# A change to a kernel

A Trainium2 kernel in raw Bass. Each change is traced through the code before it is run; then its result is given, and at the end why.

## The inputs

The reference program's inputs, by name, type and shape:

~~~text
x: float32 [8, 256, 128]
ctx_1024: float32 [8, 256, 128]
g_xattn: float32 [2]
g_ffn: float32 [2]
L0_xattn_Wq: float32 [128, 128]
L0_xattn_bq: float32 [128]
L0_xattn_Wk: float32 [128, 128]
L0_xattn_bk: float32 [128]
L0_xattn_Wv: float32 [128, 128]
L0_xattn_bv: float32 [128]
L0_xattn_Wo: float32 [128, 128]
L0_xattn_bo: float32 [128]
L0_ffn_integration_weight: float32 [128]
L0_ffn_mu: float32 [128]
L0_ffn_router_w1: float32 [128, 32]
L0_ffn_router_b1: float32 [32]
L0_ffn_router_w2: float32 [32, 8]
L0_ffn_router_b2: float32 [8]
L0_ffn_halt_w1: float32 [128, 32]
L0_ffn_halt_b1: float32 [32]
L0_ffn_halt_w2: float32 [32, 1]
L0_ffn_halt_b2: float32 [1]
L0_ffn_expert_w1: float32 [8, 256, 64]
L0_ffn_expert_b1: float32 [8, 64]
L0_ffn_expert_w2: float32 [8, 64, 384]
L0_ffn_expert_b2: float32 [8, 384]
L0_ffn_shared_w1: float32 [256, 64]
L0_ffn_shared_b1: float32 [64]
L0_ffn_shared_w2: float32 [64, 384]
L0_ffn_shared_b2: float32 [384]
L0_ffn_shared_weight: float32 []
L0_ffn_refine_w1: float32 [128, 256]
L0_ffn_refine_b1: float32 [256]
L0_ffn_refine_w2: float32 [256, 128]
L0_ffn_refine_b2: float32 [128]
L1_ffn_Wr: float32 [128, 8]
L1_ffn_br: float32 [8]
L1_ffn_W1: float32 [8, 128, 512]
L1_ffn_b1: float32 [8, 512]
L1_ffn_W2: float32 [8, 128, 512]
L1_ffn_b2: float32 [8, 512]
L1_ffn_W3: float32 [8, 512, 128]
L1_ffn_b3: float32 [8, 128]
~~~

## The kernel

This version passes the check below. Parts that the changes do not touch are left out, as marked.

~~~python
from contextlib import ExitStack
import concourse.bass as bass
from concourse import mybir
F32 = mybir.dt.float32
F32R = mybir.dt.float32r
BF16 = mybir.dt.bfloat16
U32 = mybir.dt.uint32
U16 = mybir.dt.uint16
I32 = mybir.dt.int32
F8 = mybir.dt.float8e4
ALU = mybir.AluOpType
ACT = mybir.ActivationFunctionType
AX = mybir.AxisListType
B, S, D = 8, 256, 128
T = B * S
P = 128
NT = T // P
CH = 512
NC = T // CH
TC = CH // P
BC = CH // S
H, HD = 16, 8
PAIRS = H // 2
GROUPS = H // 4
PAIR_AFTER = (0, 2, 4, 6, 8, 10, 12, 14)
MAXIMA_AFTER = (1, 9)
LEAD = PAIRS + 4
ROWS = 6 * HD
EPS = 1e-5
E = 8
HID = 64
DT = 0.1
FF = 512
MT = FF // P
ONE_BF16 = 0x3F80
CAP = 40.0
REGION = T
BLOCKS = (2 * T + E * (P - 1)) // P
SLOTS = (E - 1) * REGION + BLOCKS * P
ROW = D + 2
WCOLS = 2 * FF + MT * D + 2 * MT
B1_AT, B2_AT, W3_AT = 2 * FF, 2 * FF + MT, 2 * FF + 2 * MT
W_BUFS, X_BUFS = 4, 8
AHEAD = 3
GR = 2 * TC
class Chain:
    def __init__(self, engine, semaphore):
        self.engine, self.semaphore, self.n = engine, semaphore, 0
    def then(self, instruction):
        instruction.then_inc(self.semaphore, 1)
        self.n += 1
    def wait(self):
        self.engine.wait_ge(self.semaphore, self.n)
def flamingo(nc, a, out):
    ctx = ExitStack()
    with ctx:
        def sb(name, shape, dt=F32):
            return ctx.enter_context(nc.sbuf_tensor(name, shape, dt))
        def sem(name):
            return ctx.enter_context(nc.semaphore(name))
        x = sb("x", [P, NT, D])
        xn = sb("xn", [P, NT, D])
        xT = sb("xT", [P, T])
        ident = sb("ident", [P, P])
        identb = sb("identb", [P, P], BF16)
        stats = sb("stats", [P, NT, 6])
        meanvar = sb("meanvar", [P, NT, 2])
        rstd = sb("rstd", [P, NT])
        minus_half = sb("minus_half", [P, NT])
        gates = sb("gates", [P, 4])
        tg = sb("tg", [P, 4])
        rw1 = sb("rw1", [P, 32])
        rw2 = sb("rw2", [32, E])
        rb1 = sb("rb1", [32, 1])
        rb2 = sb("rb2", [P, E])
        ew1 = sb("ew1", [P, 2, E * HID])
        eb1 = sb("eb1", [P, 4])
        ew2 = sb("ew2", [P, 4, 3 * D])
        eb2 = sb("eb2", [P, 3 * D])
        choice_rows = sb("choice_rows", [P, 6])
        eb2_parts = sb("eb2_parts", [P, 2, 3 * D], BF16)
        eb2_rows = sb("eb2_rows", [P, 2, 3 * D], BF16)
# ... lines 83 to 97 left out
        def sa(name, shape, dt=F32):
            return stage_a.enter_context(nc.sbuf_tensor(name, shape, dt))
# ... lines 100 to 108 left out
        rest = sa("rest", [P, 2, CH])
        parts = sa("parts", [P, NC, 2, 3, CH], BF16)
        qs = sa("qs", [P, PAIRS, T], BF16)
        ks = sa("ks", [P, PAIRS, T], BF16)
        v_all = xT[:].rearrange("p (t h d) -> p t h d", h=H, d=HD)
        v_aug = sa("v_aug", [P, BC, 2, H, 32])
        probs = sa("probs", [P, 2, 4, 2, S])
        negmax = sa("negmax", [P, PAIRS, 2, 2])
        max_parts = sa("max_parts", [P, 2, 2, 2, 2, 4], BF16)
        maxT = sa("maxT", [16, 2, S], BF16)
        sumsT = sa("sumsT", [P, CH // 32, 32])
        recip = sa("recip", [P, CH // 32, 2])
# ... lines 121 to 124 left out
        def sm(name, shape, dt=F32):
            return stage_b.enter_context(nc.sbuf_tensor(name, shape, dt))
# ... lines 127 to 154 left out
        def sc(name, shape, dt=F32):
            return stage_c.enter_context(nc.sbuf_tensor(name, shape, dt))
# ... lines 157 to 168 left out
        before, ones = route_b[:, 0:P], route_b[:, P:2 * P]
# ... lines 170 to 208 left out
        stacked = nc.dram_tensor("stacked", [2, D, 6, T], BF16).ap()
        sorted_x = nc.dram_tensor("sorted_x", [SLOTS, ROW], F32).ap()
        sorted_y = nc.dram_tensor("sorted_y", [2 * T + SLOTS, D], F32).ap()
        psum = ctx.enter_context(nc.psum_tensor("psum", [P, 8, CH], F32))
        bank = [psum[:, i, :] for i in range(8)]
# ... lines 214 to 217 left out
        for b in range(B):
            for h in range(H):
                slots.append(("head", b, h))
                if h in MAXIMA_AFTER and b + 1 < B:
                    slots.append(("max", b + 1, MAXIMA_AFTER.index(h)))
        slot_of = {what: n for n, what in enumerate(slots)}
# ... lines 224 to 237 left out
        v_ready = sem("v_ready")
        parts_ready = sem("parts_ready")
        stacked_out = [sem(f"stacked_out{c}") for c in range(NC)]
        stacks_in = [sem(f"stacks_in{c}") for c in range(NC)]
        key_ones = sem("key_ones")
        v_aug_ready = sem("v_aug_ready")
        s1_ready = sem("s1_ready")
        max_done = sem("max_done")
        max_parts_ready = sem("max_parts_ready")
        max_rows_in = [sem(f"max_rows_in{half}") for half in range(2)]
# ... lines 248 to 251 left out
        y_psum = sem("y_psum")
        x1_ready = sem("x1_ready")
        dve_step = sem("dve_step")
        pool_step = sem("pool_step")
# ... lines 256 to 332 left out
        N_CONSTS = 9
        N_WEIGHTS = 23
        N_SMALL2 = 8
        block = ctx.enter_context(nc.Block())
        def chunk(c):
            return slice(c * CH, (c + 1) * CH)
        ROUTE_AT = (5, 7)
        RANK_AT = NT * E
        TOTAL_AT = RANK_AT + NC * GR * E
        READS = tuple((step, c) for c in range(NC) for step in ("choose", "slots"))
        def gate_use(it, c):
            return (4 + 3 * it) * c + 4 * NC * it
        @block.sync
        def _(sp):
            xv = a["x"].rearrange("(t p) f -> p t f", p=P)
            sp.dma_start(x[:, 0:TC, :], xv[:, 0:TC, :]).then_inc(x_in[0], 16)
            for dst, src in ((ident, a["ident"]), (wqT, a["wqT"]), (wkT, a["wkT"]), (wvT, a["wvT"])):
                sp.dma_start(dst[:], src).then_inc(consts_in, 16)
            sp.dma_start(ctxT[:], a["ctxT"]).then_inc(ctx_in, 16)
            for c in range(1, NC):
                sp.dma_start(x[:, c * TC:(c + 1) * TC, :], xv[:, c * TC:(c + 1) * TC, :]).then_inc(x_in[c], 16)
            for dst, src in ((rw1, "rw1"), (rw2, "rw2"), (rb1, "rb1"), (ew1, "ew1"), (eb1, "eb1"), (ew2, "ew2"), (eb2, "eb2"),
                             (choice_rows, "choice_rows"), (sw1, "sw1"), (sb1, "sb1"), (sw2, "sw2"), (sb2, "sb2"), (hw2, "hw2"),
                             (mu, "mu"), (iota24, "iota24"), (fw1, "fw1"), (fb1, "fb1"), (fw2, "fw2")):
                sp.dma_start(dst[:], a[src]).then_inc(weights_in, 16)
            for dst, src in ((rb2, "rb2"), (hb2, "hb2"), (iw, "iw"), (fb2, "fb2")):
                sp.dma_start(dst[:], a[src].partition_broadcast(P)).then_inc(weights_in, 16)
            sp.dma_start(shared_w[:, 0:1], a["shared_w"].partition_broadcast(P)).then_inc(weights_in, 16)
            for h in range(2):
                sp.dma_start(ks[64 * h + ROWS:64 * h + ROWS + 2, :, :].bitcast(U16), a["key_ones"].rearrange("r (p n) -> r p n", p=PAIRS)).then_inc(key_ones, 16)
            def stack_out(c):
                sp.wait_ge(parts_ready, c + 1)
                pc = parts[:, c]
                for s, r0, r1, lo in ((0, 0, 3, 0), (0, 3, 4, 2), (0, 4, 6, 1)):
                    sp.dma_start(stacked[s, :, r0:r1, chunk(c)], pc[:, s, lo:lo + r1 - r0, :]).then_inc(stacked_out[c], 16)
                for r0, r1, part in ((0, 3, 2), (3, 5, 1), (5, 6, 0)):
                    sp.dma_start(stacked[1, :, r0:r1, chunk(c)],
                                 pc[:, 1, part:part + 1, :].to_broadcast([P, r1 - r0, CH])).then_inc(stacked_out[c], 16)
            def stack_in(c):
                sp.wait_ge(stacked_out[c], 96)
                for h in range(2):
                    rows = slice(64 * h, 64 * h + ROWS)
                    view = stacked.rearrange("s (p a d) r n -> s a (d r) p n", a=2, d=HD)
                    sp.dma_start(qs[rows, :, chunk(c)], view[0, h, :, :, chunk(c)]).then_inc(stacks_in[c], 16)
                    sp.dma_start(ks[rows, :, chunk(c)], view[1, h, :, :, chunk(c)]).then_inc(stacks_in[c], 16)
            def place_maxima(b, half):
                sp.wait_ge(exp_done, slot_of["max", b, half] + 1)
                for h in range(2):
                    for r in range(2):
                        row = 64 * h + ROWS + r
                        sp.dma_start(qs[row:row + 1, 4 * half:4 * half + 4, b * S:(b + 1) * S],
                                     maxT[8 * h + 4 * r:8 * h + 4 * r + 4, half, :]).then_inc(max_rows_in[half], 16)
# ... lines 385 to 398 left out
            for b in range(3, B):
                place_maxima(b, 0)
                place_maxima(b, 1)
            sp.wait_ge(x1_ready, B)
            sp.dma_start(choice_sel.bitcast(U16), a["choice_sel"]).then_inc(selectors_in, 16)
            sp.dma_start(weight_sel, a["weight_sel"]).then_inc(selectors_in, 16)
# ... lines 405 to 409 left out
            for c in range(NC):
                sp.dma_start(ctxm[:, c * TC:(c + 1) * TC, :], cv[:, c * TC:(c + 1) * TC, :]).then_inc(ctx2_in, 16)
            for dst, src in ((wr[:], a["wr"]), (br[:], a["br"].partition_broadcast(P)), (b3[:], a["b3"]), (iota8[:], a["iota8"]),
                             (route_f[:], a["route_f"]), (route_b[:].bitcast(U16), a["route_b"]), (seen[:, 0, :].bitcast(U16), a["seen0"]),
                             (xp[:, :, :, D:D + 1].rearrange("p t k o -> p (t k) o").bitcast(U32), a["home"])):
                sp.dma_start(dst, src, allow_slow_non_contiguous=True).then_inc(small2_in, 16)
            sp.wait_ge(table_ready, 1)
            def load_weights(j):
                expert = sp.value_load(table[0:1, j, 0:1], min_val=0, max_val=E - 1)
                w = a["wall"][bass.ds(expert, 1)].rearrange("o p n -> (o p) n")
                if j >= W_BUFS:
                    sp.wait_ge(gated_ready, MT * (j - W_BUFS + 1))
                sp.dma_start(wb[:, j % W_BUFS, 0:W3_AT], w[:, 0:W3_AT]).then_inc(w_in[j % W_BUFS], 16)
                if j >= W_BUFS:
                    sp.wait_ge(down_psum, j - W_BUFS + 1)
                sp.dma_start(wb[:, j % W_BUFS, W3_AT:], w[:, W3_AT:]).then_inc(w3_in[j % W_BUFS], 16)
            def load_rows(j):
                start = sp.value_load(table[0:1, j, 1:2], min_val=0, max_val=SLOTS - P)
                if j >= X_BUFS:
                    sp.wait_ge(yb_out[j % X_BUFS], 16 * (j // X_BUFS))
                sp.dma_start(xb[:, j % X_BUFS, :], sorted_x[bass.ds(start, P), :]).then_inc(xb_in[j % X_BUFS], 16)
# ... lines 431 to 453 left out
        def _(pool):
            steps = Chain(pool, pool_step)
            steps.then(nc.gpsimd.memset(minus_half[:], -0.5))
            def rstd_of_chunk(norm, c):
                pool.wait_ge(stats_ready, NC * norm + c + 1)
                r = rstd[:, c * TC:(c + 1) * TC]
                steps.then(nc.gpsimd.tensor_scalar(r, meanvar[:, c * TC:(c + 1) * TC, 1], EPS, None, ALU.add))
                steps.wait()
                nc.gpsimd.tensor_tensor(r, r, minus_half[:, 0:TC], ALU.pow).then_inc(rstd_ready, 1)
            def rstd_of(norm):
                for c in range(NC):
                    rstd_of_chunk(norm, c)
            def rstd_of_first():
                for c in range(NC):
                    rstd_of_chunk(0, c)
# ... lines 469 to 475 left out
            def add_output_bias():
                pool.wait_ge(bo_gated, 1)
                pool.wait_ge(parts_ready, NC)
                for c in range(NC):
                    pool.wait_ge(xn_ready, c + 1)
                    xc = x[:, c * TC:(c + 1) * TC, :]
                    nc.gpsimd.tensor_tensor(xc, xc, bo[:].rearrange("p (o f) -> p o f", o=1).to_broadcast([P, TC, D]), ALU.add).then_inc(xb_ready, 1)
# ... lines 483 to 504 left out
            for b in range(B):
# ... lines 506 to 509 left out
                for s in range(2):
                    dst = v_aug[:, b % BC].rearrange("p k (g a j) c -> p (k g) a j c", a=2, j=4)
                    src = v_all[:, 2 * b:2 * b + 2].rearrange("p t (g a j) d -> p (t g) a j d", a=2, j=4)
                    nc.gpsimd.tensor_copy(dst[:, :, s, :, 16 * s:16 * s + HD], src[:, :, s]).then_inc(v_aug_ready, 1)
                if b == 1:
                    add_output_bias()
                    scale_weights()
                if b > BC and b % BC == 0:
                    rstd_of_chunk(1, b // BC - 2)
            rstd_of_chunk(1, NC - 2)
# ... lines 520 to 537 left out
            def send_rows(c, groups):
                pool.wait_ge(slots_ready, c + 1)
                pool.wait_ge(weighed, c + 1)
                pool.wait_ge(second_rows, c + 1)
                pool.wait_ge(xn_ready, 3 * NC + c + 1)
                pool.wait_ge(small2_in, 16 * N_SMALL2)
                pool.wait_ge(slots_cleared, 16)
                for g in groups:
                    t, k = c * TC + g // 2, g % 2
                    nc.gpsimd.indirect_dma_start(sorted_x, bass.IndirectOffsetOnAxis(ap=slot[:, 2 * t + k:2 * t + k + 1], axis=0),
                                                 xp[:, t, k, :], None).then_inc(rows_out[c], 16)
# ... lines 549 to 561 left out
        def _(act):
            for dst, src in ((qk_bias, a["qk_bias"]), (gates, a["gates"]), (bv, a["bv"].partition_broadcast(P)),
                             (bo, a["bo"].partition_broadcast(P)), (wo, a["wo"])):
                act.dma_start(dst[:], src).then_inc(consts_in, 16)
            act.wait_ge(consts_in, 16 * N_CONSTS)
            nc.scalar.activation(tg[:], gates[:], ACT.Tanh).then_inc(tg_ready, 1)
            for c in range(NC):
# ... lines 569 to 571 left out
                for s in range(2):
# ... lines 573 to 575 left out
                    nc.scalar.activation(qk[:, s, :], ps[:], ACT.Identity, bias=qk_bias[:, s:s + 1]).then_inc(qk_high, 1)
                    nc.scalar.activation(parts[:, c, s, 2, :], ps[:], ACT.Identity, bias=qk_bias[:, s:s + 1]).then_inc(qk_high, 1)
            for n, (what, b, h) in enumerate(slots):
                act.wait_ge(s2_ready, n + 1)
# ... lines 580 to 583 left out
                else:
                    g = GROUPS * b + h // 4
                    if h % 4 == 0 and g >= 2:
                        act.wait_ge(pv_done, g - 1)
                    nc.scalar.activation(probs[:, g % 2, h % 4, :, :], s2[n % 2].rearrange("p (k q) -> p k q", k=2), ACT.Exp,
                                         scale=float(HD) ** -0.5).then_inc(exp_done, 1)
            act.wait_ge(weights_in, 16 * N_WEIGHTS)
            for c in range(NC):
                act.wait_ge(xT_psum, NC + c + 1)
                nc.scalar.copy(xT[:, chunk(c)], bank[c][:]).then_inc(xT_ready, 1)
            act.wait_ge(x1_ready, B)
            for c in range(NC):
                act.wait_ge(router_psum, c + 1)
# ... lines 597 to 603 left out
            for n in range(0, 8 * NC, 2):
                k, j, c = n % 8 // 4, n % 4, n // 8
                act.wait_ge(chosen_psum, n + 1)
                nc.scalar.activation(chosen[:, k, j, c, :], bank[4 + n % 4][:], ACT.Copy, saturate=False).then_inc(chosen_ready, 1)
            for n in range(2 * NC):
                act.wait_ge(weight_psum, n + 1)
                nc.scalar.copy(weight[:, n % 2, n // 2, :], bank[n % 4][:]).then_inc(weight_ready, 1)
            steps = Chain(act, act_step)
            def gelus(it, c):
                n = NC * it + c
                for j in range(4):
                    e = 4 * n + j
                    act.wait_ge(hidden_psum, 5 * n + j + 1)
                    if e >= 2:
                        act.wait_ge(masked_first, e - 1)
                        act.wait_ge(masked_second, e - 1)
                    nc.scalar.activation(unmasked[:, e % 2, :], bank[(5 * n + j) % 2][:], ACT.Gelu, bias=eb1[:, j:j + 1]).then_inc(gelu_done, 1)
                act.wait_ge(hidden_psum, 5 * n + 5)
                nc.scalar.activation(shared_h[:, c, :], bank[(5 * n + 4) % 2][0:96, :], ACT.Gelu, bias=sb1[:, 0:1]).then_inc(gelu_done, 1)
            def softplus(it, c):
                for k in range(3):
                    u = 3 * (NC * it + c) + k
                    act.wait_ge(capped_ready, u + 1)
                    t = soft[:, k, c % 2, :]
                    steps.then(nc.scalar.activation(t, t, ACT.Exp))
                    steps.wait()
                    nc.scalar.activation(t, t, ACT.Ln, bias=1.0).then_inc(ln_done, 1)
            def sigmoids(it, c):
                n = NC * it + c
                if n:
                    act.wait_ge(state_ready, n)
                outs = [(halt, hb2[:, 0:1])] + [(sig_g[:, k, :], sb2[:, 2:3] if k == 0 else 0.0) for k in range(3)]
                if it:
                    outs += [(sig_a[:, k, :], sb2[:, 0:1] if k == 0 else 0.0) for k in range(3)]
                for i, (dst, bias) in enumerate(outs):
                    w = gate_use(it, c) + i
                    act.wait_ge(gate_psum, w + 1)
                    nc.scalar.activation(dst[:] if i == 0 else dst, bank[5 + w % 3][:], ACT.Sigmoid, bias=bias).then_inc(sigmoid_done, 1)
            for it in range(2):
                for c in range(NC):
# ... lines 644 to 648 left out
            for c in range(NC):
                for m in range(2):
                    act.wait_ge(refine_psum, 2 * c + m + 1)
                    if c >= 1 and m == 0:
                        act.wait_ge(refined_psum, c)
                    nc.scalar.activation(w2t[:, m, :], bank[m][:], ACT.Gelu, bias=fb1[:, m:m + 1]).then_inc(refine_h_ready, 1)
# ... lines 655 to 657 left out
            def copy_xT3(c):
                act.wait_ge(xT_psum, 3 * NC + c + 1)
                nc.scalar.copy(xT[:, chunk(c)], bank[6][:]).then_inc(xT_ready, 1)
                tc = slice(c * TC, (c + 1) * TC)
                nc.scalar.copy(xp[:, tc, 1, 0:D], xp[:, tc, 0, 0:D]).then_inc(second_rows, 1)
            def second_weights(c):
                act.wait_ge(gap2_ready, c + 1)
                tc = slice(c * TC, (c + 1) * TC)
                nc.scalar.activation(w_top[:, tc, 1], gap2[:, tc], ACT.Exp).then_inc(w2nd_ready, 1)
# ... lines 667 to 690 left out
            def copy_rowsT(j):
                act.wait_ge(xbT_psum, j + 1)
                if j >= 2:
                    act.wait_ge(up2_psum, j - 1)
                nc.scalar.copy(xbT[:, j % 2, :], bank[6 + j % 2][:, 0:P]).then_inc(xbT_ready, 1)
# ... lines 696 to 707 left out
        def _(dve):
            steps = Chain(dve, dve_step)
            def layer_norm_stats(c):
                for t in range(c * TC, (c + 1) * TC):
                    steps.then(nc.vector.bn_stats(stats[:, t, :], x[:, t, :]))
                steps.wait()
                for t in range(c * TC, (c + 1) * TC):
                    last = nc.vector.bn_aggr(meanvar[:, t, :], stats[:, t, :])
                last.then_inc(stats_ready, 1)
            def layer_norm_apply(c, n):
                dve.wait_ge(rstd_ready, n)
                for t in range(c * TC, (c + 1) * TC):
                    last = nc.vector.tensor_scalar(xn[:, t, :], x[:, t, :], meanvar[:, t, 0:1], rstd[:, t:t + 1],
                                                   ALU.subtract, ALU.mult)
                last.then_inc(xn_ready, 1)
            def layer_norm_rows(c):
                dve.wait_ge(rstd_ready, 3 * NC + c + 1)
                for t in range(c * TC, (c + 1) * TC):
                    last = nc.vector.tensor_scalar(xp[:, t, 0, 0:D], x[:, t, :], meanvar[:, t, 0:1], rstd[:, t:t + 1],
                                                   ALU.subtract, ALU.mult)
                last.then_inc(xn_ready, 1)
# ... lines 729 to 735 left out
            dve.wait_ge(consts_in, 16 * N_CONSTS)
            steps.then(nc.vector.tensor_copy(identb[:], ident[:]))
            dve.wait_ge(tg_ready, 1)
            nc.vector.tensor_scalar(bo[:], bo[:], tg[:, 0:1], None, ALU.mult).then_inc(bo_gated, 1)
            for c in range(NC):
# ... lines 741 to 744 left out
                for s in range(2):
                    pc = parts[:, c, s]
                    dve.wait_ge(qk_high, 4 * c + 2 * s + 2)
                    nc.vector.tensor_tensor(rest[:, s, :], qk[:, s, :], pc[:, 2, :], ALU.subtract).then_inc(qk_used, 1)
# ... lines 749 to 752 left out
                    if s == 0:
                        steps.then(last)
                last.then_inc(parts_ready, 1)
            def maxima(b, p):
                n = PAIRS * b + p
                dve.wait_ge(s1_ready, n + 1)
                i = s1[n % 2][0]
                nc.vector.tensor_reduce(negmax[:, p].rearrange("p h q -> p (h q)"), psum[:, i:i + 2, :].rearrange("p h (q k) -> p (h q) k", q=2),
                                        AX.X, ALU.max, negate=True).then_inc(max_done, 1)
            def split_maxima(b, half):
                dve.wait_ge(max_done, PAIRS * b + 4 * half + 4)
                if b:
                    dve.wait_ge(s2_ready, slot_of["max", b - 1, half] + 1)
                high, low = (max_parts[:, half, :, :, r, :] for r in range(2))
                exact = negmax[:, 4 * half:4 * half + 4].rearrange("p c h q -> p q h c")
                steps.then(nc.vector.tensor_copy(high, exact))
                steps.wait()
                nc.vector.tensor_tensor(low, exact, high, ALU.subtract).then_inc(max_parts_ready, 1)
# ... lines 771 to 783 left out
            def residual(b):
                dve.wait_ge(y_psum, b + 1)
                if b % BC == 0:
                    dve.wait_ge(xb_ready, b // BC + 1)
                xb = x[:, 2 * b:2 * b + 2, :].rearrange("p t f -> p (t f)")
                nc.vector.scalar_tensor_tensor(xb, o[b % 2][:, 0:2 * D], tg[:, 0:1], xb, ALU.mult, ALU.add).then_inc(x1_ready, 1)
            def maxima_of(n):
                if n < B * PAIRS:
                    b, p = n // PAIRS, n % PAIRS
                    maxima(b, p)
                    if p % 4 == 3:
                        split_maxima(b, p // 4)
            for n in range(LEAD):
                maxima_of(n)
            for b in range(B):
                for p in range(PAIRS):
                    if p == 2 and b > 0:
                        normalise(b - 1)
                    if p == 5 and b > 0:
                        residual(b - 1)
                    if b > 1 and b % BC == 1:
                        if p == 3:
                            dve.wait_ge(x1_ready, b - 1)
                            layer_norm_stats(b // BC - 1)
                        if p == 6:
                            layer_norm_apply(b // BC - 1, NC + b // BC)
                    maxima_of(PAIRS * b + LEAD + p)
            normalise(B - 1)
            residual(B - 1)
            dve.wait_ge(x1_ready, B)
            layer_norm_stats(NC - 1)
            layer_norm_apply(NC - 1, 2 * NC)
# ... lines 816 to 848 left out
            for n in range(1, 8 * NC, 2):
                k, j, c = n % 8 // 4, n % 4, n // 8
                dve.wait_ge(chosen_psum, n + 1)
                nc.vector.tensor_copy(chosen[:, k, j, c, :], bank[4 + n % 4][:], saturate=False).then_inc(routeT32_ready, 1)
            dve.wait_ge(chosen_ready, 4 * NC)
            dve.wait_ge(weight_psum, 2 * NC)
            def mask_first(it, c):
                for j in range(4):
                    e = 4 * (NC * it + c) + j
                    dve.wait_ge(gelu_done, 5 * (NC * it + c) + j + 1)
                    nc.vector.tensor_tensor(hidden[:, 0, j, c, :], unmasked[:, e % 2, :], chosen[:, 0, j, c, :], ALU.mult).then_inc(masked_first, 1)
            def softplus(it, c):
                def capped(k):
                    u = 3 * (NC * it + c) + k
                    dve.wait_ge(soft_psum, u + 1)
                    nc.vector.tensor_scalar(soft[:, k, c % 2, :], bank[2 + u % 3][:], sb2[:, 1:2] if k == 0 else 0.0, CAP,
                                            ALU.add, ALU.min).then_inc(capped_ready, 1)
                def uncapped(k):
                    u = 3 * (NC * it + c) + k
                    dve.wait_ge(ln_done, u + 1)
                    t = soft[:, k, c % 2, :]
                    nc.vector.scalar_tensor_tensor(t, bank[2 + u % 3][:], sb2[:, 1:2] if k == 0 else 0.0, t, ALU.add, ALU.max).then_inc(soft_done, 1)
# ... lines 871 to 876 left out
            def scale_first(c):
                s = [soft[:, k, c % 2, :] for k in range(3)]
                dve.wait_ge(soft_done, 3 * c + 3)
                steps.then(nc.vector.tensor_scalar(s[0], s[0], shared_w[:, 2:3], None, ALU.mult))
                steps.then(nc.vector.tensor_tensor(s[1], s[1], weight[:, 0, c, :], ALU.mult))
                steps.then(nc.vector.tensor_tensor(s[2], s[2], weight[:, 1, c, :], ALU.mult))
# ... lines 883 to 906 left out
            def scale_second(c):
                dve.wait_ge(soft_done, 3 * (NC + c) + 3)
                for k in range(3):
                    sk = soft[:, k, c % 2, :]
                    steps.then(nc.vector.scalar_tensor_tensor(sk, xT[:, chunk(c)], mu[:, 0:1], sk, ALU.subtract, ALU.mult))
# ... lines 912 to 955 left out
            def fuse(b):
                dve.wait_ge(exp2_done, b + 1)
                steps.then(nc.vector.reciprocal(sums2[:, b, :], sums2[:, b, :]))
                steps.wait()
                steps.then(nc.vector.tensor_scalar(sums2[:, b, :], sums2[:, b, :], tg[:, 1:2], None, ALU.mult))
                steps.wait()
                dve.wait_ge(fused_psum, b + 1)
                for q in range(2):
                    xt = x[:, 2 * b + q, :]
                    last = nc.vector.scalar_tensor_tensor(xt, bank[4 + b % 2][:, q * D:(q + 1) * D], sums2[:, b, q:q + 1], xt, ALU.mult, ALU.add)
                last.then_inc(x3_ready, 1)
# ... lines 967 to 990 left out
            def weights_of(c):
                tc = slice(c * TC, (c + 1) * TC)
                first, second, exps = xp[:, tc, 0, D + 1], xp[:, tc, 1, D + 1], w_top[:, tc, 1]
                dve.wait_ge(w2nd_ready, c + 1)
                steps.then(nc.vector.tensor_scalar(gap2[:, tc], exps, 1.0, None, ALU.add))
                steps.wait()
                steps.then(nc.vector.reciprocal(gap2[:, tc], gap2[:, tc]))
                steps.wait()
                nc.vector.tensor_scalar(first, gap2[:, tc], tg[:, 3:4], None, ALU.mult)
                nc.vector.scalar_tensor_tensor(second, gap2[:, tc], tg[:, 3:4], exps, ALU.mult, ALU.mult).then_inc(weighed, 1)
            def slots_of(c):
                dve.wait_ge(rank_psum, c + 1)
                ranks = bank[7][:, RANK_AT + c * GR * E:RANK_AT + (c + 1) * GR * E].rearrange("p (g e) -> p g e", e=E)
                nc.vector.tensor_tensor(place[:], ranks, is_top[:, c * TC:(c + 1) * TC, :, :].rearrange("p t k e -> p (t k) e"),
                                        ALU.mult).then_inc(counts_read, 1)
                dve.wait_ge(counts_read, READS.index(("slots", c)) + 1)
                steps.then(nc.vector.tensor_reduce(slot_f[:, c * GR:(c + 1) * GR], place[:], AX.X, ALU.add))
                steps.wait()
                nc.vector.tensor_copy(slot[:, c * GR:(c + 1) * GR], slot_f[:, c * GR:(c + 1) * GR]).then_inc(slots_ready, 1)
            for b in range(B + 2):
                if b < B:
                    dve.wait_ge(scores_psum, b + 1)
                    nc.vector.tensor_reduce(negmax2[:, b, :], bank[b % 2][:].rearrange("p (q k) -> p q k", q=2), AX.X, ALU.max,
                                            negate=True).then_inc(negmax2_ready, 1)
                if b > 1:
                    fuse(b - 2)
                    if b % BC == 1:
                        dve.wait_ge(x3_ready, b - 1)
                        layer_norm_stats(b // BC - 1)
                    if b % BC == 0 and b > BC:
                        layer_norm_rows(b // BC - 2)
                if b in (5, 7, 9):
# ... lines 1023 to 1063 left out
            def keep_result(j):
                dve.wait_ge(down_psum, j + 1)
                if j >= X_BUFS:
                    dve.wait_ge(yb_out[j % X_BUFS], 16 * (j // X_BUFS))
                nc.vector.tensor_scalar(yb[:, j % X_BUFS, :], bank[4 + j % 2][:, 0:D], xb[:, j % X_BUFS, D + 1:ROW], None, ALU.mult).then_inc(yb_ready, 1)
# ... lines 1069 to 1088 left out
        def _(pe):
            pe.wait_ge(consts_in, 16 * N_CONSTS)
            for c in range(NC):
# ... lines 1092 to 1095 left out
                    pe.wait_ge(v_ready, c - 1)
                for t in range(TC):
                    last = nc.tensor.transpose(bk[0][:, t * P:(t + 1) * P], xn[:, c * TC + t, :], ident[:])
                last.then_inc(xT_psum, 1)
                if c == 0:
                    pe.wait_ge(ctx_in, 16)
                nc.tensor.matmul(bk[2][:], wkT[:], ctxT[:, chunk(c)], start=True, stop=True)
                for t in range(TC):
                    n = (c * TC + t) * P
                    nc.tensor.matmul(bk[3][:, t * D:(t + 1) * D], ctxT[:, n:n + P], wvT[:], start=True, stop=True)
                pe.wait_ge(xT_ready, c + 1)
                nc.tensor.matmul(bk[1][:], wqT[:], xT[:, chunk(c)], start=True, stop=True).then_inc(qkv_psum, 1)
            def scores_by_query(b, p):
                n = PAIRS * b + p
                if n >= 2:
                    pe.wait_ge(max_done, n - 1)
                for q in range(2):
                    for h in range(2):
                        last = nc.tensor.matmul(bank[s1[n % 2][h]][:, q * S:(q + 1) * S],
                                                qs[64 * h:64 * h + ROWS, p, b * S + q * P:b * S + (q + 1) * P],
                                                ks[64 * h:64 * h + ROWS, p, b * S:(b + 1) * S], start=True, stop=True)
                last.then_inc(s1_ready, 1)
            def transpose_maxima(b, half):
                n = slot_of["max", b, half]
                pe.wait_ge(max_parts_ready, 2 * b + half + 1)
                if n >= 2:
                    pe.wait_ge(exp_done, n - 1)
                for q in range(2):
                    last = nc.tensor.transpose(s2[n % 2].bitcast(BF16)[0:16, q * P:(q + 1) * P],
                                               max_parts[:, half, q].rearrange("p h r c -> p (h r c)"), identb[:])
                last.then_inc(s2_ready, 1)
            def scores_by_key(b, h):
                n = slot_of["head", b, h]
                if h % 8 == 0:
                    pe.wait_ge(max_rows_in[h // 8], 64 * (b + 1))
                if n >= 2:
                    pe.wait_ge(exp_done, n - 1)
                rows = slice(64 * (h % 2), 64 * (h % 2) + ROWS + 2)
                for k in range(2):
                    last = nc.tensor.matmul(s2[n % 2][:, k * S:(k + 1) * S],
                                            ks[rows, h // 2, b * S + k * P:b * S + (k + 1) * P],
                                            qs[rows, h // 2, b * S:(b + 1) * S], start=True, stop=True)
                last.then_inc(s2_ready, 1)
            def weigh_values(b, g):
                pe.wait_ge(exp_done, slot_of["head", b, 4 * g + 3] + 1)
                if g == 0:
                    pe.wait_ge(v_aug_ready, 2 * b + 2)
                    if b >= 2:
                        pe.wait_ge(x1_ready, b - 1)
                for k in range(2):
                    for j in range(4):
                        last = nc.tensor.matmul(o[b % 2][32 * j:32 * j + 32, (g // 2) * S:(g // 2 + 1) * S],
                                                v_aug[:, b % BC, k, 4 * g + j, :], probs[:, g % 2, j, k, :],
                                                start=(g % 2 == 0 and k == 0), stop=(g % 2 == 1 and k == 1), skip_group_check=True)
                last.then_inc(pv_done, 1)
            def project(b):
                pe.wait_ge(attn_ready, b + 1)
                for q in range(2):
                    for half in range(2):
                        last = nc.tensor.matmul(o[b % 2][:, q * D:(q + 1) * D], attnT[:, b % 2, half, q * P:(q + 1) * P], wo[:, half, :],
                                                start=(half == 0), stop=(half == 1))
                last.then_inc(y_psum, 1)
            pe.wait_ge(qk_high, 4 * NC)
            pe.wait_ge(v_ready, NC)
            pe.wait_ge(stacks_in[0], 64)
            for n in range(LEAD):
                scores_by_query(n // PAIRS, n % PAIRS)
                if n in (5, 9):
                    transpose_maxima(0, n // 8)
            pe.wait_ge(key_ones, 32)
            for b in range(B):
                for h in range(H):
                    scores_by_key(b, h)
                    if h in MAXIMA_AFTER and b + 1 < B:
                        transpose_maxima(b + 1, MAXIMA_AFTER.index(h))
                    if h == 1 and b:
                        weigh_values(b - 1, GROUPS - 1)
                    if h in PAIR_AFTER:
                        n = PAIRS * b + LEAD + PAIR_AFTER.index(h)
                        if n < B * PAIRS:
                            if n % (BC * PAIRS) == 0:
                                pe.wait_ge(stacks_in[n // (BC * PAIRS)], 64)
                            scores_by_query(n // PAIRS, n % PAIRS)
                    if h % 4 == 1 and h > 4:
                        weigh_values(b, h // 4 - 1)
                    if h == 8 and b > 0:
                        project(b - 1)
            weigh_values(B - 1, GROUPS - 1)
            def transpose_chunk(c, norm, first):
                pe.wait_ge(xn_ready, NC * norm + c + 1)
                for t in range(TC):
                    last = nc.tensor.transpose(bank[first + c][:, t * P:(t + 1) * P], xn[:, c * TC + t, :], ident[:])
                last.then_inc(xT_psum, 1)
            pe.wait_ge(max_done, PAIRS * B)
            for c in range(NC - 1):
                transpose_chunk(c, 1, 0)
            project(B - 1)
            pe.wait_ge(weights_in, 16 * N_WEIGHTS)
            pe.wait_ge(x1_ready, B)
            transpose_chunk(NC - 1, 1, 0)
            for c in range(NC):
                pe.wait_ge(xT_ready, NC + c + 1)
                if c >= 2:
                    pe.wait_ge(router_h_ready, c - 1)
                nc.tensor.matmul(bank[4 + c % 2][0:32, :], rw1[:], xT[:, chunk(c)], start=True, stop=True).then_inc(router_psum, 1)
            for c in range(NC):
                pe.wait_ge(router_h_ready, c + 1)
                for t in range(TC):
                    n = c * TC + t
                    last = nc.tensor.matmul(bank[6][:, n * E:(n + 1) * E], router_h[:, c, t * P:(t + 1) * P], rw2[:], start=True, stop=True)
            last.then_inc(logits_psum, 1)
            pe.wait_ge(route_ready, 1)
            pe.wait_ge(selectors_in, 32)
            for c in range(NC):
                for t in range(TC):
                    last = nc.tensor.transpose(bank[c][:, t * P:(t + 1) * P], route[:, c * TC + t, :], ident[:])
                last.then_inc(routeT_psum, 1)
            for n in range(8 * NC):
                k, j, c = n % 8 // 4, n % 4, n // 8
                pe.wait_ge(routeT_ready, c + 1)
                if n >= 4 and n % 2 == 0:
                    pe.wait_ge(chosen_ready, n // 2 - 1)
                if n >= 4 and n % 2 == 1:
                    pe.wait_ge(routeT32_ready, NC + n // 2 - 1)
                nc.tensor.matmul(bank[4 + n % 4][:], choice_sel[:, k, j, :], routeT[:, c, :], start=True, stop=True).then_inc(chosen_psum, 1)
            pe.wait_ge(routeT_ready, NC)
            pe.wait_ge(routeT32_ready, NC)
            for n in range(2 * NC):
                if n >= 4:
                    pe.wait_ge(weight_ready, n - 3)
                nc.tensor.matmul(bank[n % 4][:], weight_sel[:, n % 2, :], routeT32[:, n // 2, :], start=True, stop=True).then_inc(weight_psum, 1)
            pe.wait_ge(weight_ready, 2 * NC)
            pe.wait_ge(chosen_ready, 4 * NC)
            pe.wait_ge(routeT32_ready, NC + 4 * NC)
            pe.wait_ge(eb2_ready, 1)
            def hidden_units(it, c):
                n = NC * it + c
                if it:
                    pe.wait_ge(state_ready, c + 1)
                for j in range(5):
# ... lines 1236 to 1238 left out
                    if j < 4:
                        w, dst = ew1[:, :, j * P:(j + 1) * P], bank[m % 2][:]
                    else:
                        w, dst = sw1, bank[m % 2][0:96, :]
                    last = nc.tensor.matmul(dst, w[:, 0, :], xT[:, chunk(c)], start=True, stop=not it)
                    if it:
                        last = nc.tensor.matmul(dst, w[:, 1, :], v[:, c, :], start=False, stop=True)
                    last.then_inc(hidden_psum, 1)
            def controller(dst, k, part, c):
                cols = slice(part * D, (part + 1) * D)
                if k == 0:
                    return nc.tensor.matmul(dst, sw2[:, cols], shared_h[:, c, :], start=True, stop=True)
                nc.tensor.matmul(dst, eb2_rows[:, k - 1, cols], routeT[:, c, :], start=True, stop=False)
                for j in range(4):
                    last = nc.tensor.matmul(dst, ew2[:, j, cols], hidden[:, k - 1, j, c, :], start=False, stop=(j == 3))
                return last
            def soft_parts(it, c):
                n = NC * it + c
                pe.wait_ge(gelu_done, 5 * n + 5)
                pe.wait_ge(masked_first, 4 * n + 4)
                pe.wait_ge(masked_second, 4 * n + 4)
                for k in range(3):
                    u = 3 * n + k
                    if u >= 3:
                        pe.wait_ge(soft_done, u - 2)
                    controller(bank[2 + u % 3][:], k, 1, c).then_inc(soft_psum, 1)
            def gate_parts(it, c):
                for i in range(7 if it else 4):
                    w = gate_use(it, c) + i
                    if w >= 3:
                        pe.wait_ge(sigmoid_done, w - 2)
                    dst = bank[5 + w % 3][:]
                    if i == 0:
                        last = nc.tensor.matmul(dst, hw2[:], shared_h[:, c, :], start=True, stop=True)
                    else:
                        last = controller(dst, (i - 1) % 3, 2 if i < 4 else 0, c)
                    last.then_inc(gate_psum, 1)
            for it in range(2):
# ... lines 1277 to 1282 left out
            for c in range(NC):
# ... lines 1284 to 1286 left out
                for m in range(2):
                    if c:
                        pe.wait_ge(refine_h_ready, 2 * (c - 1) + m + 1)
                    nc.tensor.matmul(bank[m][:], fw1[:, m * P:(m + 1) * P], xT[:, chunk(c)], start=True, stop=True).then_inc(refine_psum, 1)
                pe.wait_ge(refine_h_ready, 2 * c + 2)
                if c >= 2:
# ... lines 1293 to 1306 left out
            def rows_to_columns(c):
                pe.wait_ge(xn_ready, 3 * NC + c + 1)
                if c:
                    pe.wait_ge(xT_ready, 3 * NC + c)
                for t in range(TC):
                    last = nc.tensor.transpose(bank[6][:, t * P:(t + 1) * P], xp[:, c * TC + t, 0, 0:D], ident[:])
                last.then_inc(xT_psum, 1)
            def route_logits(c):
                if c == 0:
                    pe.wait_ge(small2_in, 16 * N_SMALL2)
                pe.wait_ge(xT_ready, 3 * NC + c + 1)
                if c:
                    pe.wait_ge(counts_read, READS.index(("choose", c)))
                for t in range(TC):
                    n = c * TC + t
                    last = nc.tensor.matmul(bank[7][:, n * E:(n + 1) * E], xT[:, n * P:(n + 1) * P], wr[:], start=True, stop=True)
                last.then_inc(logits2_psum, 1)
            def route_ranks(c):
# ... lines 1325 to 1329 left out
                tops = is_top[:, c * TC:(c + 1) * TC, :, :].rearrange("p t k e -> p (t k) e")
                dst = bank[7][:, at:at + GR * E].rearrange("p (g e) -> p g e", e=E)
                nc.tensor.matmul(dst, before, tops, start=True, stop=False)
                nc.tensor.matmul(dst, ones, seen[:, c:c + 1, :].to_broadcast([P, GR, E]), start=False, stop=False)
                for g in range(GR - 1):
                    last = nc.tensor.matmul(dst[:, g + 1:GR, :], ones, tops[:, g:g + 1, :].to_broadcast([P, GR - 1 - g, E]),
                                            start=False, stop=(g == GR - 2))
                last.then_inc(rank_psum, 1)
            for b in range(B + 2):
                if b in (5, 7, 9):
                    rows_to_columns((b - 5) // 2)
                if b < B:
                    if b >= 2:
                        pe.wait_ge(exp2_done, b - 1)
                    for q in range(2):
                        last = nc.tensor.matmul(bank[b % 2][:, q * S:(q + 1) * S], xT[:, (2 * b + q) * P:(2 * b + q + 1) * P],
                                                ctxT2[:, b * S:(b + 1) * S], start=True, stop=True)
                    last.then_inc(scores_psum, 1)
                if 0 < b <= B:
# ... lines 1349 to 1376 left out
            pe.wait_ge(counts_read, len(READS))
            nc.tensor.matmul(bank[7][:, TOTAL_AT:TOTAL_AT + E], ones, seen[:, NC, :], start=True, stop=True).then_inc(total_psum, 1)
            pe.wait_ge(x3_ready, B)
            pe.wait_ge(share_ready, 1)
# ... lines 1381 to 1386 left out
            for c in range(NC):
# ... lines 1388 to 1390 left out
                for t in range(TC):
                    last = nc.tensor.matmul(bank[6 + c % 2][:, t * D:(t + 1) * D], shareT[:, c, t * P:(t + 1) * P], b3[:], start=True, stop=True)
                last.then_inc(bias3_psum, 1)
            pe.wait_ge(shareT_ready, NC)
            def rows_T(j):
                pe.wait_ge(xb_in[j % X_BUFS], 16 * (j // X_BUFS + 1))
                if j >= 2:
                    pe.wait_ge(xbT_ready, j - 1)
                else:
                    pe.wait_ge(bias3_added, NC - 1 + j)
                nc.tensor.transpose(bank[6 + j % 2][:, 0:P], xb[:, j % X_BUFS, 0:D], ident[:]).then_inc(xbT_psum, 1)
            def up(j):
                w = wb[:, j % W_BUFS, :]
                pe.wait_ge(w_in[j % W_BUFS], 16 * (j // W_BUFS + 1))
                pe.wait_ge(xbT_ready, j + 1)
                if j >= 2:
                    pe.wait_ge(gated_ready, MT * (j - 1))
                for i, psum in enumerate((up1_psum, up2_psum)):
                    for m in range(MT):
                        last = nc.tensor.matmul(bank[2 * i + j % 2][:, m * P:(m + 1) * P], w[:, i * FF + m * P:i * FF + (m + 1) * P],
                                                xbT[:, j % 2, :], start=True, stop=True)
                    last.then_inc(psum, 1)
            def down(j):
                w = wb[:, j % W_BUFS, W3_AT:W3_AT + MT * D]
                pe.wait_ge(w3_in[j % W_BUFS], 16 * (j // W_BUFS + 1))
                pe.wait_ge(gated_ready, MT * (j + 1))
                if j >= 2:
                    pe.wait_ge(yb_ready, j - 1)
                for m in range(MT):
                    last = nc.tensor.matmul(bank[4 + j % 2][:, 0:D], gated[:, j % 2, m, :], w[:, m * D:(m + 1) * D],
                                            start=(m == 0), stop=(m == MT - 1))
                last.then_inc(down_psum, 1)
# ... lines 1423 to 1431 left out
def lay_out(i, np):
# ... lines 1433 to 1466 left out
    return {
# ... lines 1468 to 1473 left out
        "shared_w": f["shared_weight"].reshape(1), "iota24": np.broadcast_to(np.tile(np.arange(E, dtype=np.float32), 3), (P, 24)),
# ... lines 1475 to 1483 left out
        "wqT": i["L0_xattn_Wq"].T, "wkT": i["L0_xattn_Wk"].T, "wvT": i["L0_xattn_Wv"].T,
        "wo": wo.reshape(P, 2, D), "key_ones": np.full((2, PAIRS * T), ONE_BF16, np.uint16),
        "qk_bias": np.stack([i["L0_xattn_bq"], i["L0_xattn_bk"]], 1),
        "bv": i["L0_xattn_bv"], "bo": i["L0_xattn_bo"],
        "gates": np.broadcast_to(np.concatenate([i["g_xattn"], i["g_ffn"]]), (P, 4)),
    }
_OUTS = [((8, 256, 128), 'float32')]
def kernel(**inputs):
# ... lines 1492 to 1497 left out
    arrays = lay_out(i, _np)
    nc = _bacc.Bacc("TRN2", target_bir_lowering=False, num_devices=1)
    a = {}
    feed = {}
    for name, v in arrays.items():
        v = c(v)
        feed[f"in_{name}_dram"] = v
        a[name] = nc.dram_tensor(f"in_{name}_dram", v.shape, _mybir.dt.from_np(v.dtype), kind="ExternalInput").ap()
    out = nc.dram_tensor("out_0_dram", (T, D), F32, kind="ExternalOutput").ap()
# ... lines 1507 to 1510 left out
~~~

## The check

Each version is built for the chip and then run in the instruction-level simulator with its race detector on. The run must end, and the outputs must be finite and agree with the reference within bounds. A version can fail by a data race, a semaphore race, a deadlock, NaN or inf, wrong values, a read of memory that it has not written, or a refusal by the build. The simulator fills memory that was never written with NaN and refuses most reads of bytes that still belong to an earlier tile. The race detector takes semaphore waits and drains, with what follows from them, as order. Queue order serves between TensorE's matmuls and transposes, except in the row-tile case below; on another engine it does not order a compute instruction's write after an earlier compute instruction's read, whatever the distance. It also counts as data races, when nothing orders them, two engines on one PSUM bank and 32-partition quadrant, reads included; two matmuls from different row tiles of one tiling mode into one bank and quadrant; and two Pool instructions in which different Q7 cores both read or both write the same 16 partitions, the cores being counted from each operand's start partition. A wait on an engine's compute instruction covers its earlier compute instructions. Most reads of SBUF or PSUM bytes last written under another tensor's name are refused, padding included.

## Change 1, to the kernel above

~~~diff
--- before.py
+++ after.py
@@ -24,6 +24,7 @@
 GROUPS = H // 4
 PAIR_AFTER = (0, 2, 4, 6, 8, 10, 12, 14)
 MAXIMA_AFTER = (1, 9)
+FILL = {0: 3, 2: 1, 4: 1, 6: 1, 8: 4, 10: 3, 12: 2}
 LEAD = PAIRS + 4
 ROWS = 6 * HD
 EPS = 1e-5
@@ -1148,6 +1149,9 @@
                                                 v_aug[:, b % BC, k, 4 * g + j, :], probs[:, g % 2, j, k, :],
                                                 start=(g % 2 == 0 and k == 0), stop=(g % 2 == 1 and k == 1), skip_group_check=True)
                 last.then_inc(pv_done, 1)
+            def keep_busy(dst, times, first=False):
+                for _ in range(times):
+                    nc.tensor.matmul(dst, identb[:], parts[:, 0, 0, 0, 0:S], start=first, stop=False, skip_group_check=True)
             def project(b):
                 pe.wait_ge(attn_ready, b + 1)
                 for q in range(2):
@@ -1158,7 +1162,9 @@
             pe.wait_ge(qk_high, 4 * NC)
             pe.wait_ge(v_ready, NC)
             pe.wait_ge(stacks_in[0], 64)
+            pe.wait_ge(parts_ready, 1)
             for n in range(LEAD):
+                keep_busy(o[0][:, S:2 * S], 2, True)
                 scores_by_query(n // PAIRS, n % PAIRS)
                 if n in (5, 9):
                     transpose_maxima(0, n // 8)
@@ -1175,7 +1181,17 @@
                         if n < B * PAIRS:
                             if n % (BC * PAIRS) == 0:
                                 pe.wait_ge(stacks_in[n // (BC * PAIRS)], 64)
+                            if b and h in FILL:
+                                if h == 0 and b >= 2:
+                                    pe.wait_ge(x1_ready, b - 1)
+                                keep_busy(o[b % 2][:, S:2 * S], FILL[h])
                             scores_by_query(n // PAIRS, n % PAIRS)
+                    if b == B - 2 and 8 <= h <= 12:
+                        keep_busy(o[b % 2][:, S:2 * S], 1)
+                    if b == B - 1:
+                        if h == 0:
+                            pe.wait_ge(max_done, PAIRS * B)
+                        keep_busy(bank[0][:, 0:S], 1, True)
                     if h % 4 == 1 and h > 4:
                         weigh_values(b, h // 4 - 1)
                     if h == 8 and b > 0:
~~~

### Trace

**Step 1. The hunks.**
- Constants: a new dict `FILL`, keys 0 to 12, counts 3,1,1,1,4,3,2.
- New `keep_busy(dst, times, first)`: TensorE matmuls of `identb[:]` (bf16 [128,128]) by `parts[:, 0, 0, 0, 0:S]` (bf16 [128,256]), with `start=first, stop=False` and no increment.
- Lead: a new wait `parts_ready >= 1`, then two fills of `o[0][:, S:2*S]` before each of 12 `scores_by_query`.
- Main loop: for b >= 1 and h in `FILL`, fills of `o[b % 2][:, S:2*S]`, with a wait `x1_ready >= b-1` at h = 0 for b >= 2. For b = 6 and h = 8..12 there is one more fill each. For b = 7 there is a wait `max_done >= 64` at h = 0 and one fill of `bank[0][:, 0:S]` per h.

**Step 2. Operands and their writers.** Both operands are bf16 in SBUF. The output is 128 partitions by 256 fp32 columns, 1 KiB, within one 2 KiB bank.

`identb` is written on VectorE by `steps.then(nc.vector.tensor_copy(identb[:], ident[:]))`, ahead of the chunk loop whose end is `last.then_inc(parts_ready, 1)`. A wait on that increment covers VectorE's earlier instructions, so the new `parts_ready >= 1` covers `identb`.

Who writes part 0 of chunk 0, s = 0? The lines after the `rest` subtraction are left out. `stack_out` sends `(0, 0, 3, 0)`, all three parts of s = 0, after only `parts_ready >= c+1`. The PE wait is the same one, so the bytes are complete under the name `parts`.

**Step 3. Are `parts` bytes reused while still read?** The last read is at b = 7, h = 15. Stage-b tensors may share stage-a space. SP's later loads, `choice_sel` among them, follow `sp.wait_ge(x1_ready, B)`. x1_ready = 8 needs `residual(7)`, which needs `project(7)`, queued on PE after all the fills and raising `y_psum`. ACT's router step also waits for `x1_ready` B. Pool lines 520 to 537 are left out and not guessed at.

**Step 4. The lead fills of `o[0]`.** The definitions of `o`, `s1` and `s2` are left out. The banks were used before by the projections. Their readers are covered: `qk_high >= 16`, `v_ready >= 4`, and PE's own earlier `xT_ready` waits for each chunk. The first later writer is `weigh_values(0, 0)`, with start=True, later on the same queue. No reader of `o[0]` lies between.

**Step 5. Do fills break an open accumulation in `o`?** The Trainium skill's PSUM page says a start matmul clears the bits of the whole bank in the quadrants written, while one without it clears none.

Take b = 3, bank `o[1]`. PE order: h = 0 three fills; 2 and 4 one each; h = 5 `weigh_values(3,0)`; h = 6 one; h = 8 four; h = 9 `weigh_values(3,1)`; h = 10 three; h = 12 two; h = 13 `weigh_values(3,2)`. At b = 4, h = 1 comes `weigh_values(3,3)`.

Groups 0 and 1 accumulate in columns 0:256. The fills at h = 6 and 8 fall between them, but have start=False and write 256:512, so they neither clear those bits nor touch that data. Group 2 begins after the last fill, with start=True over four 32-partition quadrants and all 256 columns, so every filler value is overwritten. Between groups 2 and 3 the fills go to `o[0]` (b = 4). For b = 6 the extra fills at h = 8 to 12 also end before h = 13.

`project(b-1)` at h = 8 and `weigh_values(b-1, 3)` at h = 1 use the other bank. The filler is harmless here.

**Step 6. Readers of `o[b % 2]` when the fills start.** At b = 2, h = 0 the bank held batch 0. Its last printed reader is `residual(0)`, reading `o[0][:, 0:2*D]` and raising `x1_ready` to 1; PE waits for b-1 = 1 before filling. `normalise(0)` is partly left out, but `project(0)` waits for `attn_ready`, and `residual(0)` follows it.

b = 1 has no such wait: `o[1]` has no attention user yet, and its projection readers were covered in Step 4. Is its start=False NaN-prone? The projections wrote the bank's data, so either accumulate or overwrite is finite.

For b = 6, h = 0, n = 48+12+0 = 60 < 64, so the guarded block and its wait for 5 run. Fills at h = 8, 10, 12 from `FILL` are skipped (n = 64, 65, 66), while the separate extra fills sit behind the earlier wait. b = 7 skips `FILL` altogether: n = 68.

**Step 7. Can the earlier `x1_ready` wait deadlock?** At PE b = 3, h = 0 the value needed is 2, from `residual(1)` in VectorE's b = 2, p = 5. Before it VectorE runs maxima 28 to 32. PE issued scores through n = 16+12+7 = 35 in b = 2. `project(1)` ran at b = 2, h = 8. `split_maxima(3,1)` at n = 31 needs the s2 slot `("max", 2, 1)`, issued at PE b = 1. At b = 2 the wait is for `residual(0)`, which needs `xb_ready`; Pool gives that after its b = 1 copies, with no printed later PE dependence. No cycle appears.

**Step 8. `bank[0]` at b = 7.** The last scores, n = 63, are issued at b = 6, h = 6. VectorE takes maximum 63 at b = 6, p = 3, after `normalise(5)`, which depends on `weigh_values(5,3)` at PE b = 6, h = 1. So `max_done` reaches 64 without anything from b = 7, and the wait ends.

Is `bank[0]` an `s1` bank? The definition is unseen, but the code guards `transpose_chunk` into banks 0 to 2 by exactly `max_done >= PAIRS*B`, which protects `s1`. This supports the placement without proving it. Each fill is start=True there, over finished maxima, and transposes overwrite it later in queue order.

**Step 9. Row tiles.** Scores use K = 48 or 50 at row 0 or 64; fills use K = 128. Queue order fails between different row tiles of one tiling mode in one bank and quadrant; would fills race with the scores in `bank[0]`? The order runs through `s1_ready`, VectorE's reduction and `max_done`. In `o`, `weigh_values`, `project` and fills all use K = 128: column tiles differ, rows do not.

**Step 10. Group flags.** Fills leave stop=False with `skip_group_check=True`. `project` and the transposes start groups of their own. The Trainium skill says `last_mm` has no observable effect; whether the builder objects is not shown.

**Step 11. Forecast.** No failure was found. The riskiest access is the fill of `o[b % 2]` at h = 0 beside VectorE's residual read, closed by `pe.wait_ge(x1_ready, b - 1)`. Remaining doubt lies in the unseen bank assignment and the group check. The version should pass.

Verdict before the run: it passes the check (chance of passing: 88 in 100).

### Result

The version passed the check.

## Why change 1 passed

A near version produced NaN or inf:

~~~text
NonfiniteError: recip has 16384 nonfinite elements, 25%
~~~

From that version to this one:

~~~diff
--- before.py
+++ after.py
@@ -1150,7 +1150,7 @@
                                                 start=(g % 2 == 0 and k == 0), stop=(g % 2 == 1 and k == 1), skip_group_check=True)
                 last.then_inc(pv_done, 1)
-            def keep_busy(dst, times):
+            def keep_busy(dst, times, first=False):
                 for _ in range(times):
-                    nc.tensor.matmul(dst, identb[:], parts[:, 0, 0, 0, 0:S], start=True, stop=True, skip_group_check=True)
+                    nc.tensor.matmul(dst, identb[:], parts[:, 0, 0, 0, 0:S], start=first, stop=False, skip_group_check=True)
             def project(b):
                 pe.wait_ge(attn_ready, b + 1)
@@ -1165,5 +1165,5 @@
             pe.wait_ge(parts_ready, 1)
             for n in range(LEAD):
-                keep_busy(o[0][:, S:2 * S], 2)
+                keep_busy(o[0][:, S:2 * S], 2, True)
                 scores_by_query(n // PAIRS, n % PAIRS)
                 if n in (5, 9):
@@ -1192,5 +1192,5 @@
                         if h == 0:
                             pe.wait_ge(max_done, PAIRS * B)
-                        keep_busy(bank[0][:, 0:S], 1)
+                        keep_busy(bank[0][:, 0:S], 1, True)
                     if h % 4 == 1 and h > 4:
                         weigh_values(b, h // 4 - 1)
~~~

The fills could most easily have broken the open sum in `o[b % 2]`. For b = 1 to 6, `weigh_values(b, 0)` runs at h = 5 and `weigh_values(b, 1)` at h = 9. Both accumulate in columns 0:256, since `start=(g % 2 == 0 and k == 0)`. The fills at h = 6 and h = 8 come between them and write columns 256:512 of the same bank.

The rule is from the Trainium skill's PSUM page: a matmul that starts a group clears the written-bits of the whole 2 KiB bank over the quadrants it writes, and a matmul without it adds only where the bit is set. `start=first` with `first` False therefore keeps group 0's bits.

In the near version, `start=True, stop=True` cleared them, so group 1 overwrote group 0. The copies into `v_aug` place even groups at column 0 of each 32 and odd groups at column 16. Group 1's matmul then likely leaves zeros in group 0's rows, a zero sum, and inf in `recip`; the filling of the other `v_aug` columns and `normalise` are not fully printed. One group of four lost fits the 25%. The count 16384 does not follow from `recip`'s 4096 elements (128 x 16 x 2) and stays unexplained.

The trace in hindsight. The forecast was right. Step 5 decided it: it ran b = 3 through h = 0 to 13, found the fills at h = 6 and 8 between groups 0 and 1, and closed them with start=False and the whole-bank clear.



Step 6 took it from unseen lines that the projections had written `o[1]` before the first start=False fill at b = 1. Steps 4 and 8 lacked the definitions of `o`, `s1` and `s2`; step 2 lacked the line that writes part 0. The pass settles, in the simulator, that these produce no NaN and no reported race, and that the builder accepts groups left at `stop=False`. The near version's run confirms the danger named in step 5.

To carry over. When filler matmuls are put into a PSUM bank where another accumulation is still open, check their start flag as well as their columns: on trn2 a start clears the written-bits of the whole bank in every quadrant written.
